# A change to a kernel

A Trainium2 kernel in Tile for eight cores. Each change is traced through the code before it is run; then its result is given, and at the end why.

## The inputs

From the reference program:

~~~python
kernel_name = 'mk_xattn_ffn_d1_seqx_r8_a23d23'
~~~

The reference program's inputs, by name, type and shape, before any split over the cores:

~~~text
x: bfloat16 [32, 64, 128]
ctx_1024: bfloat16 [32, 64, 128]
fside_BxSx3_0: bfloat16 [32, 64, 3]
L0_xattn_Wq: bfloat16 [128, 128]
L0_xattn_bq: bfloat16 [128]
L0_xattn_Wk: bfloat16 [128, 128]
L0_xattn_bk: bfloat16 [128]
L0_xattn_Wv: bfloat16 [128, 128]
L0_xattn_bv: bfloat16 [128]
L0_xattn_Wo: bfloat16 [128, 128]
L0_xattn_bo: bfloat16 [128]
L0_xattn_dist_emb: bfloat16 [33, 16]
L0_ffn_gate_wi: bfloat16 [128, 512]
L0_ffn_gate_bi: bfloat16 [512]
L0_ffn_gate_wo: bfloat16 [512, 128]
L0_ffn_gate_bo: bfloat16 [128]
L0_ffn_exp_wi: bfloat16 [8, 128, 512]
L0_ffn_exp_bi: bfloat16 [8, 512]
L0_ffn_exp_wo: bfloat16 [8, 512, 128]
L0_ffn_exp_bo: bfloat16 [8, 128]
~~~

## The kernel

This version passes the check below.

~~~python
import contextlib
import math
import ml_dtypes
import numpy as np
from concourse import bass, mybir
BF = mybir.dt.bfloat16
F16 = mybir.dt.float16
F32 = mybir.dt.float32
I32 = mybir.dt.int32
ACTF = mybir.ActivationFunctionType
ALU = mybir.AluOpType
AX = mybir.AxisListType
ET = mybir.EngineType
SELU_L = 1.0507009873554805
SELU_A = 1.6732632423543772
NB = 4
L = 64
D = 128
H = 16
HD = 8
E = 8
F = 512
FC = 4
NTOK = NB * L
C = 32
ISQ = 1.0 / math.sqrt(HD)
def input_shard_spec():
    ax = ("core_a", "core_b", "hbm")
    return {
        "x": (ax, None, None),
        "ctx_1024": (ax, None, None),
        "fside_BxSx3_0": (ax, None, None),
    }
def _consts():
    p = np.arange(128)
    thr = ((p % 32) + 1.0) ** 2 * (25.0 / 1024.0)
    h8 = (p[:, None] // HD) % 8 == np.arange(8)[None, :]
    mks = p[:, None] // 32 == np.arange(4)[None, :]
    iota = np.broadcast_to(np.arange(1, C + 1) - 512.0, (128, C))
    return np.concatenate(
        [thr[:, None], -(thr * (1 - 2.0 ** -21))[:, None], mks, h8, iota], axis=1
    ).astype(np.float32)
def bc(ap, axis, n):
    v = ap.unsqueeze(axis)
    shape = list(v.shape)
    shape[axis] = n
    return v.to_broadcast(shape)
def kernel(tc, ins, outs):
    nc = tc.nc
    out = outs[0]
    x, ctx, fs = ins["x"], ins["ctx_1024"], ins["fside_BxSx3_0"]
    de = ins["L0_xattn_dist_emb"]
    colf_d = nc.inline_tensor(_consts(), name="c_colf")
    DVE, ACT, PE, POOL = nc.vector, nc.scalar, nc.tensor, nc.gpsimd
    with (
        tc.sbuf_pool(name="c", bufs=1) as cp,
        tc.sbuf_pool(name="w", bufs=3) as wp,
        tc.psum_pool(name="ps", bufs=4) as pp,
        tc.manual_schedule(),
    ):
        def ct_(shape, dt, name):
            return cp.tile(shape, dt, name=name)
        def bank(name, pool=pp, tag="s"):
            return pool.tile([128, 512], F32, name=name, tag=tag)
        pq = ct_([128, 2, L, 3], BF, "pq")
        pk = ct_([128, 2, 3], BF, "pk")
        xt = ct_([128, 2, D], BF, "xt")
        xp = ct_([128, 2, D], BF, "xp")
        ct = ct_([128, 2, D], BF, "ct")
        colf = ct_([128, 14 + C], F32, "colf")
        Wq, Wk, Wv, Wo = [ct_([D, D], BF, n) for n in ("Wq", "Wk", "Wv", "Wo")]
        emb = ct_([128, 2 * H], BF, "emb")
        bz = ct_([128, 9, D], BF, "bz")
        brow = bz[:, 0:4, :]
        gbo, gbi, ebi, ebo, e0 = [bz[:, 4 + i, :] for i in range(5)]
        gwi = ct_([D, F], BF, "gwi")
        gwo = ct_([D, FC, D], BF, "gwo")
        ewi = ct_([D, E, F], BF, "ewi")
        ewo = ct_([D, E, FC, D], BF, "ewo")
        z = ct_([128, 512], BF, "z")
        DVE.memset(z[:], 0.0)
        DVE.memset(bz[:].rearrange("p a b -> p (a b)"), 0.0)
        DVE.memset(e0[0:1], 1.0)
        e0c = bc(e0, 1, 2)
        bkd = ct_([128, 2, 2, 64], BF, "bkd")
        DVE.memset(bkd[:].rearrange("p a b c -> p (a b c)"), 0.0)
        def pairv(ap):
            return ap[:, :, :].rearrange("b s d -> (b s) d").rearrange("(a p) d -> p a d", p=128)
        fsf = fs[:, :, :].rearrange("b k c -> (b k c)")
        sld, gld = nc.sync.dma_start, nc.gpsimd.dma_start
        n3 = L * 3
        fsb = fsf.rearrange("(a b f) -> b a f", b=2, f=n3)
        pqv = [pq[64 * hb:64 * hb + 64].rearrange("p a k c -> p a (k c)") for hb in range(2)]
        sld(out=pqv[0], in_=bc(fsb[0], 0, 64))
        sld(out=pk[:], in_=fsf.rearrange("(a p c) -> p a c", p=128, c=3))
        sld(out=xt[:], in_=pairv(x))
        sld(out=ct[:], in_=pairv(ctx))
        sld(out=Wk[:], in_=ins["L0_xattn_Wk"][:, :])
        sld(out=Wv[:], in_=ins["L0_xattn_Wv"][:, :])
        sld(out=colf[:], in_=colf_d[:, :])
        sld(out=Wq[:], in_=ins["L0_xattn_Wq"][:, :])
        sld(out=brow[0:1, 0, :], in_=ins["L0_xattn_bq"][:].unsqueeze(0))
        sld(out=Wo[:], in_=ins["L0_xattn_Wo"][:, :])
        sld(out=gwi[:], in_=ins["L0_ffn_gate_wi"][:, :])
        sld(out=gwo[:], in_=ins["L0_ffn_gate_wo"][:, :].rearrange("(c p) h -> p c h", c=FC))
        sld(out=brow[0:1, 3, :], in_=ins["L0_xattn_bo"][:].unsqueeze(0))
        bvb = ct_([128, 1], BF, "bvb")
        bvr = ct_([128, 128], BF, "bvr")
        sld(out=bvb[:], in_=ins["L0_xattn_bv"][:].rearrange("(p o) -> p o", o=1))
        sld(out=gbi[0:FC], in_=ins["L0_ffn_gate_bi"][:].rearrange("(c p) -> c p", c=FC))
        sld(out=gbo[0:1], in_=ins["L0_ffn_gate_bo"][:].unsqueeze(0))
        sld(out=ebi[0:E * FC], in_=ins["L0_ffn_exp_bi"][:, :].rearrange("e (c p) -> (e c) p", c=FC))
        sld(out=ebo[0:E], in_=ins["L0_ffn_exp_bo"][:, :])
        sld(out=xp[:].rearrange("p a d -> p (a d)"), in_=x[:, :, :].rearrange("b s d -> (b s d)").rearrange("(p f) -> p f", p=128))
        for g in range(2):
            e2 = slice(4 * g, 4 * g + 4)
            sld(out=ewi[:, e2, :], in_=ins["L0_ffn_exp_wi"][e2, :, :].rearrange("e h f -> h e f"))
            sld(out=ewo[:, e2], in_=ins["L0_ffn_exp_wo"][e2, :, :].rearrange("e (c p) h -> p e c h", c=FC))
        lna = ct_([128, 1], F32, "lna")
        DVE.memset(lna[:], math.log(SELU_A))
        dummy = ct_([1, 1], F32, "dummy")
        ACT.activation(out=dummy[:], in_=lna[0:1, :], func=ACTF.Exp)
        mhalf = ct_([128, 2], F32, "mhalf")
        DVE.memset(mhalf[:], -0.5)
        vm = ct_([128, NB, 8, 18], F16, "vm")
        QB = ct_([128, 2, 2, 128], F16, "QB")
        DVE.memset(vm[:].rearrange("p a b c -> p (a b c)"), 0.0)
        DVE.memset(QB[:].rearrange("p a b c -> p (a b c)"), 0.0)
        for c in range(2):
            DVE.memset(vm[64 * c:64 * c + 64, :, :, 16 + c], 1.0)
        def heat(tile, n, w=512):
            for _ in range(n):
                PE.matmul(tile[:, 0:w], lhsT=z[:, 0:128], rhs=z[:, 0:w], start=True, stop=True, skip_group_check=True)
        one = ct_([128, 128], BF, "one")
        gld(out=pqv[1], in_=bc(fsb[1], 0, 64))
        POOL.memset(one[:], 1.0)
        id2 = ct_([128, 64], F16, "id2")
        POOL.affine_select(out=id2[:], in_=one[:, 0:64], pattern=[[-1, 64]], compare_op=ALU.is_equal, fill=0.0, base=0, channel_multiplier=1)
        POOL.affine_select(out=id2[:], in_=id2[:], pattern=[[-1, 64]], compare_op=ALU.not_equal, fill=1.0, base=-64, channel_multiplier=1)
        sel_w = ct_([128, L, 32], F16, "sel_w")
        ACT.copy(out=sel_w[:, 32:64], in_=bc(id2[:, 32:64], 2, 32))
        DVE.tensor_copy(out=sel_w[:, 0:32], in_=bc(id2[:, 0:32], 2, 32))
        ident = ct_([128, 128], BF, "ident")
        POOL.affine_select(out=ident[:], in_=one[:], pattern=[[-1, 128]], compare_op=ALU.is_equal, fill=0.0, base=0, channel_multiplier=1)
        gld(out=bkd[0:1], in_=bc(ins["L0_xattn_bk"][:].rearrange("(h f) -> h f", h=2).unsqueeze(0), 2, 2))
        gld(out=emb[:], in_=bass.AP(de[:, :].tensor, 0, [[0, 4], [H, 32], [1, 2 * H]]))
        id16 = ct_([128, 128], F16, "id16")
        POOL.tensor_copy(out=id16[:], in_=ident[:])
        def mm(o, lhsT, rhs, start=False, stop=True):
            PE.matmul(o, lhsT=lhsT, rhs=rhs, start=start, stop=stop, skip_group_check=True)
        warm = bank("warm")
        heat(warm, 8)
        dif = [ct_([128, 3, L], F32, "dif%d" % a) for a in range(2)]
        sq = [ct_([128, 3, L], F32, "sq%d" % a) for a in range(2)]
        for a in range(2):
            DVE.tensor_tensor(out=dif[a][:].rearrange("p c k -> p k c"), in0=pq[:, a], in1=bc(pk[:, a], 1, L), op=ALU.subtract)
            ACT.activation(out=sq[a][:], in_=dif[a][:], func=ACTF.Square)
        mv1 = ct_([128, 2, 2], F32, "mv1")
        rs1 = ct_([128, 2], F32, "rs1")
        st = [wp.tile([128, 6], F32, name="st") for _ in range(2)]
        ve1 = ct_([128, 2], F32, "ve1")
        s2 = [ct_([128, L], F32, "s2%d" % a) for a in range(2)]
        hl = [ct_([128, 2, L], F16, "hl%d" % a) for a in range(2)]
        hs = [ct_([128, L], F16, "hs%d" % a) for a in range(2)]
        def dsum(a, c):
            (DVE, POOL)[a].tensor_tensor(out=s2[a][:], in0=(s2[a][:] if c == 2 else sq[a][:, 0, :]), in1=sq[a][:, c, :], op=ALU.add)
        def dhi(a):
            DVE.tensor_scalar(out=hs[a][64:128], in0=s2[a][64:128], scalar1=30.0, scalar2=None, op0=ALU.min)
            DVE.tensor_scalar(out=hl[a][0:64, 0, :], in0=s2[a][0:64], scalar1=30.0, scalar2=None, op0=ALU.min)
        def dlo(a):
            DVE.scalar_tensor_tensor(out=hl[a][64:128, 1, :], in0=s2[a][64:128], scalar=30.0, in1=hs[a][64:128], op0=ALU.min, op1=ALU.subtract)
            DVE.scalar_tensor_tensor(out=hl[a][64:128, 0, :], in0=s2[a][0:64], scalar=30.0, in1=hl[a][0:64, 0, :], op0=ALU.min, op1=ALU.subtract)
        for i in range(2):
            DVE.bn_stats(out=st[i][:], in_=xt[:, i, :])
        dsum(1, 1)
        dsum(1, 2)
        dsum(0, 1)
        for i in range(2):
            DVE.bn_aggr(out=mv1[:, i, :], in_=st[i][:])
        dsum(0, 2)
        DVE.tensor_scalar(out=ve1[:], in0=mv1[:, :, 1], scalar1=1e-5, scalar2=None, op0=ALU.add)
        POOL.tensor_tensor(out=rs1[:], in0=ve1[:], in1=mhalf[:], op=ALU.pow)
        dhi(0)
        dlo(0)
        dhi(1)
        dlo(1)
        tp = pp.tile([128, 2, 128], BF, name="tp", tag="s")
        for i in range(2):
            PE.transpose(tp[:, i, :], ct[:, i, :], ident[:])
        ctT = ct_([128, NTOK], BF, "ctT")
        ACT.copy(out=ctT[:], in_=tp[:].rearrange("p a b -> p (a b)"))
        psk = bank("psk")
        pskv = psk[:, 0:256].rearrange("p (h n) -> p h n", h=2)
        ctv = ctT[:].rearrange("p (a b k) -> p b a k", a=2, b=2)
        for hh in range(2):
            mm(pskv[:, hh], bkd[:, hh].rearrange("p b f -> p (b f)"), e0, start=(hh == 0))
        for hb in range(2):
            for hh in range(2):
                mm(pskv[64 * hb:64 * hb + 64, hh], Wk[:, 64 * hh:64 * hh + 64], ctv[:, hb])
        kTs = ct_([128, 2, 2, L], F16, "kTs")
        pb_stack = contextlib.ExitStack()
        pb = pb_stack.enter_context(tc.psum_pool(name="pb", bufs=1))
        ACT.copy(out=hl[0][0:64, 1, :], in_=hs[0][64:128])
        ACT.copy(out=kTs[:], in_=psk[:, 0:256].rearrange("p (h a k) -> p h a k", h=2, a=2))
        KM = ct_([128, 8, 2, 2, L], F16, "KM")
        def kmask(eng, h):
            eng.tensor_scalar(out=KM[:, h].rearrange("p a b k -> p (a b k)"), in0=kTs[:].rearrange("p a b k -> p (a b k)"), scalar1=colf[:, 6 + h:7 + h], scalar2=None, op0=ALU.mult)
        embd = ct_([128, H], F32, "embd")
        POOL.tensor_tensor(out=embd[:], in0=emb[:, H:2 * H], in1=emb[:, 0:H], op=ALU.subtract)
        ebD = ct_([128, 4, H], F16, "ebD")
        POOL.tensor_tensor(out=ebD[:], in0=bc(embd[:], 1, 4), in1=bc(colf[:, 2:6], 2, H), op=ALU.mult)
        ebA = ct_([128, 4, H], F16, "ebA")
        sel_tiles = {}
        def sel(st):
            pr, jq = st // 4, st % 4
            ps = pp.tile([128, 4, 128], F32, name="selp", tag="s")
            for jj in range(4):
                j = 4 * jq + jj
                mm(ps[:, jj, :], sel_w[:, 4 * j:4 * j + 4, :].rearrange("p a b -> p (a b)"), hl[pr][:].rearrange("p a b -> p (a b)"), start=True)
            sel_tiles[st] = ps
        oh_tiles = {}
        def step(st, act):
            oh = wp.tile([128, 4, 128], BF, name="oh", bufs=5)
            ps = sel_tiles[st]
            if act:
                ACT.activation(out=oh[:], in_=ps[:], func=ACTF.Sign, bias=colf[:, 1:2])
                oh_tiles[st] = (oh, ebA)
            else:
                DVE.tensor_scalar(out=oh[:], in0=ps[:], scalar1=colf[:, 0:1], scalar2=-0.5, op0=ALU.is_ge, op1=ALU.add)
                oh_tiles[st] = (oh, ebD)
        oT = ct_([128, 2, 128], F16, "oT")
        P = [wp.tile([128, H, L], F16, name="P") for _ in range(2)]
        pT = [wp.tile([128, 8, 128], F16, name="pT") for _ in range(2)]
        with pb_stack:
            psv = pb.tile([128, NB, D], F32, name="psv", tag="S11")
            S = [[pb.tile([128, L, 8], F32, name="S%d%d" % (a, b), tag="S%d%d" % (a, b)) for b in range(2)] for a in range(2)]
            def bias(st):
                pr, jq = st // 4, st % 4
                oh, eb = oh_tiles[st]
                for jj in range(4):
                    j = 4 * jq + jj
                    for hh in range(2):
                        mm(S[pr][hh][:, 4 * j:4 * j + 4, :].rearrange("p k h -> p (k h)"), oh[:, jj, :], eb[:, :, 8 * hh:8 * hh + 8], start=(j == 0), stop=False)
            def scores(pr):
                for hh in range(2):
                    mm(S[pr][hh][:].rearrange("p k h -> p (k h)"), QB[:, hh, pr, :], KM[:, :, hh, pr, :].rearrange("p h k -> p k h"), stop=False)
            nm = {}
            def rowmax(pr, q):
                t = wp.tile([128, 8], BF, name="nm", bufs=4)
                DVE.tensor_reduce(out=t[:], in_=S[pr][q][:].rearrange("p k h -> p h k"), axis=AX.X, op=ALU.max, negate=True)
                nm[pr, q] = t
            def submax(pr, q):
                mm(S[pr][q][:].rearrange("p k h -> p (k h)"), ident[:], bc(nm[pr, q][:], 1, L))
            def expo(pr, q):
                hs_ = slice(8 * q, 8 * q + 8)
                ACT.activation(out=P[pr][:, hs_, :], in_=S[pr][q][:].rearrange("p k h -> p h k"), func=ACTF.Exp)
            def ptrans(pr, q, n):
                b = bank("pt")
                heat(b, n)
                pt = b[:].bitcast(F16)[:, 0:512].rearrange("p (a b) -> p a b", b=128)
                for hp in range(4):
                    h0 = 8 * q + 2 * hp
                    PE.transpose(pt[:, hp, :], P[pr][:, h0:h0 + 2, :].rearrange("p a b -> p (a b)"), id16[:])
                return pt
            def pevac(pr, q, pt, eng):
                eng(out=pT[pr][:, 4 * q:4 * q + 4, :], in_=pt)
            def pvmm(pr, q, po):
                v = po[:, 0:144].rearrange("p (a c) -> p a c", c=18)
                for hp in range(4 * q, 4 * q + 4):
                    for hb in range(2):
                        mm(v[64 * hb:64 * hb + 64, hp, :], pT[pr][:, hp, 64 * hb:64 * hb + 64], vm[:, 2 * pr + hb, hp, :], start=(hp == 0))
            sel(0)
            step(0, True)
            xn = ct_([128, 2, D], F16, "xn")
            for i in range(2):
                DVE.tensor_scalar(out=xn[:, i, :], in0=xt[:, i, :], scalar1=mv1[:, i, 0:1], scalar2=rs1[:, i:i + 1], op0=ALU.subtract, op1=ALU.mult)
            DVE.tensor_scalar(out=ebA[:], in0=ebD[:], scalar1=0.5, scalar2=None, op0=ALU.mult)
            sel(1)
            step(1, False)
            for b in range(NB):
                for c in range(2):
                    mm(psv[64 * c:64 * c + 64, b, :], ctT[:, L * b:L * b + L], Wv[:], start=(b == 0))
            tp = pp.tile([128, 2, 128], F16, name="tp", tag="s")
            for i in range(2):
                PE.transpose(tp[:, i, :], xn[:, i, :], id16[:])
            xnT = ct_([128, NTOK], F16, "xnT")
            ACT.copy(out=xnT[:], in_=tp[:].rearrange("p a b -> p (a b)"))
            ACT.copy(out=hl[1][0:64, 1, :], in_=hs[1][64:128])
            for h in range(2, 6):
                kmask(DVE, h)
            def vcopy(c):
                ACT.copy(
                    out=vm[64 * c:64 * c + 64, :, :, 8 * c:8 * c + 8],
                    in_=psv[64 * c:64 * c + 64].rearrange("p b (hp two d) -> p b hp two d", two=2, d=8)[:, :, :, c, :])
            for h in range(2):
                kmask(POOL, h)
            POOL.tensor_copy(out=bvr[:], in_=bc(bvb[:, 0], 1, 128))
            sel(2)
            step(2, True)
            bias(0)
            psq = bank("psq")
            mm(psq[:, 0:256], Wq[:], xnT[:], start=True)
            mm(psq[:, 0:256], brow[:, 0, :], e0c)
            for h in range(6, 8):
                kmask(DVE, h)
            for hb in range(2):
                for hh in range(2):
                    ACT.activation(
                        out=QB[64 * hb:64 * hb + 64, hh, :, 64 * hb:64 * hb + 64],
                        in_=psq[64 * hh:64 * hh + 64, 0:256].rearrange("p (a b k) -> p b a k", a=2, b=2)[:, hb],
                        func=ACTF.Copy, scale=ISQ)
            vcopy(0)
            vcopy(1)
            sel(3)
            step(3, False)
            bias(1)
            sel(4)
            step(4, True)
            bias(2)
            sel(5)
            step(5, False)
            scores(0)
            sel(6)
            step(6, True)
            bias(3)
            sel(7)
            step(7, True)
            rowmax(0, 0)
            rowmax(0, 1)
            bias(4)
            scores(1)
            bias(5)
            bias(6)
            bias(7)
            submax(0, 0)
            submax(0, 1)
            rowmax(1, 0)
            rowmax(1, 1)
            expo(0, 0)
            expo(0, 1)
            b0 = bank("pt")
            heat(b0, 1)
            submax(1, 0)
            pt0 = ptrans(0, 0, 0)
            submax(1, 1)
            pevac(0, 0, pt0, DVE.tensor_copy)
            expo(1, 0)
            expo(1, 1)
            pt1 = ptrans(0, 1, 0)
            pevac(0, 1, pt1, DVE.tensor_copy)
            pt2 = ptrans(1, 0, 0)
            po0 = bank("po")
            pvmm(0, 0, po0)
            pevac(1, 0, pt2, DVE.tensor_copy)
            pt3 = ptrans(1, 1, 0)
            pvmm(0, 1, po0)
        def attn_rc(v):
            rc = wp.tile([128, 8, 2], F32, name="rc")
            DVE.reciprocal(out=rc[:], in_=v[:, :, 16:18])
            return rc
        def attn_on(v, rc):
            on = wp.tile([128, H, HD], F16, name="on")
            DVE.tensor_tensor(out=on[:].rearrange("p (a c) d -> p a c d", c=2), in0=v[:, :, 0:16].rearrange("p a (c d) -> p a c d", c=2), in1=bc(rc[:], 3, HD), op=ALU.mult)
            return on
        def attn_out(pr, on):
            pst = pp.tile([128, 128], F16, name="pst", tag="s")
            PE.transpose(pst[:], on[:].rearrange("p a b -> p (a b)"), id16[:])
            ACT.copy(out=oT[:, pr, :], in_=pst[:])
        def oproj_pre(pr, n, pool):
            pw = bank("pw", pool, "w")
            heat(pw, n)
            mm(pw[:, 0:128], e0, brow[:, 3, :], start=True)
            mm(pw[:, 0:128], bvr[:], Wo[:])
            mm(pw[:, 0:128], ident[:], xt[:, pr, :])
            return pw
        mv2 = ct_([128, 2, 2], F32, "mv2")
        rs2 = ct_([128, 2], F32, "rs2")
        xc = ct_([128, 2, D], F16, "xc")
        yn = ct_([128, 2, D], F16, "yn")
        ynT = ct_([128, 2, 128], F16, "ynT")
        bos = ct_([128, D], BF, "bos")
        bos8 = ct_([128, D], BF, "bos8")
        wvg = gwi[:].rearrange("p (c f) -> p f c", c=FC)
        def ln2_bn(pr, pw):
            st_ = wp.tile([128, 6], F32, name="st")
            DVE.bn_stats(out=st_[:], in_=pw[:, 0:128])
            return st_
        def ln2_pow(pr):
            ve = wp.tile([128, 1], F32, name="ve")
            DVE.tensor_scalar(out=ve[:], in0=mv2[:, pr, 1:2], scalar1=1e-5, scalar2=None, op0=ALU.add)
            POOL.tensor_tensor(out=rs2[:, pr:pr + 1], in0=ve[:], in1=mhalf[:, 0:1], op=ALU.pow)
        def ln2_center(pr, pw):
            DVE.tensor_scalar(out=xc[:, pr, :], in0=pw[:, 0:128], scalar1=mv2[:, pr, 0:1], scalar2=None, op0=ALU.subtract)
        def ln2_diag(pr):
            dg = wp.tile([128, 128], F16, name="dg")
            DVE.tensor_scalar(out=dg[:], in0=id16[:], scalar1=rs2[:, pr:pr + 1], scalar2=None, op0=ALU.mult)
            return dg
        def ln2_T(pr, dg, n):
            pst = bank("pyn")
            heat(pst, n)
            mm(pst[:, 0:128], xc[:, pr, :], dg[:], start=True)
            ACT.copy(out=ynT[:, pr, :], in_=pst[:, 0:128])
        def ln2_yn(pr):
            POOL.tensor_scalar(out=yn[:, pr, :], in0=xc[:, pr, :], scalar1=rs2[:, pr:pr + 1], scalar2=None, op0=ALU.mult)
        pc = tc.psum_pool(name="pc", bufs=2)
        with pc as pc:
            def gate_pre(pr, n, pool=pc, tag="h"):
                ph = [bank("ph", pool, tag) for _ in range(2)]
                heat(ph[0], n)
                for a in range(2):
                    mm(ph[a][:, 0:256], gbi, bc(ident[:, 2 * a:2 * a + 2], 2, 128), start=True)
                return ph
            def gate_mm(pr, ph):
                for c in range(FC):
                    mm(ph[c // 2][:, 128 * (c % 2):128 * (c % 2) + 128], wvg[:, :, c], ynT[:, pr, :])
            def gate_exp(pr, ph, a):
                ex = wp.tile([128, 256], F16, name="ex2", bufs=4)
                ACT.activation(out=ex[:], in_=ph[a][:, 0:256], func=ACTF.Exp, bias=lna[:])
                return ex
            def gate_relu(pr, ph, a):
                rl = wp.tile([128, 256], F16, name="rl2", bufs=4)
                DVE.tensor_scalar(out=rl[:], in0=ph[a][:, 0:256], scalar1=0.0, scalar2=None, op0=ALU.max)
                return rl
            def gate_em(ex):
                em = wp.tile([128, 256], F16, name="em2", bufs=4)
                DVE.tensor_scalar(out=em[:], in0=ex[:], scalar1=SELU_A, scalar2=-SELU_A, op0=ALU.min, op1=ALU.add)
                return em
            def gate_out(pr, rl, em, n):
                pg = bank("pg")
                heat(pg, n)
                mm(pg[:, 0:128], e0, bos[:], start=True)
                for src, c in [(rl, 2), (rl, 3), (rl, 0), (rl, 1), (em, 0), (em, 1), (em, 2), (em, 3)]:
                    mm(pg[:, 0:128], src[c // 2][:, 128 * (c % 2):128 * (c % 2) + 128], gwo[:, c, :])
                return pg
            POOL.tensor_scalar(out=bos[:], in0=gbo, scalar1=1.0 / SELU_L, scalar2=None, op0=ALU.mult)
            POOL.tensor_scalar(out=bos8[:], in0=ebo, scalar1=1.0 / SELU_L, scalar2=None, op0=ALU.mult)
            v0 = po0[:, 0:144].rearrange("p (a c) -> p a c", c=18)
            DVE.tensor_copy(out=pT[1][:, 4:8, :], in_=pt3)
            rc0 = attn_rc(v0)
            on0 = attn_on(v0, rc0)
            po1 = bank("po")
            pvmm(1, 0, po1)
            pw0 = oproj_pre(0, 0, pc)
            pvmm(1, 1, po1)
            pw1 = oproj_pre(1, 0, pc)
            attn_out(0, on0)
            ph0 = gate_pre(0, 1)
            v1 = po1[:, 0:144].rearrange("p (a c) -> p a c", c=18)
            rc1 = attn_rc(v1)
            on1 = attn_on(v1, rc1)
            mm(pw0[:, 0:128], oT[:, 0, :], Wo[:])
            attn_out(1, on1)
            ph1 = gate_pre(1, 1, pp, "s")
            bn0 = ln2_bn(0, pw0)
            DVE.bn_aggr(out=mv2[:, 0, :], in_=bn0[:])
            ln2_pow(0)
            ln2_center(0, pw0)
            mm(pw1[:, 0:128], oT[:, 1, :], Wo[:])
            bn1 = ln2_bn(1, pw1)
            DVE.bn_aggr(out=mv2[:, 1, :], in_=bn1[:])
            dg0 = ln2_diag(0)
            ln2_pow(1)
            ln2_center(1, pw1)
            ln2_T(0, dg0, 2)
            pe = [bank("pe", pc, "w") for _ in range(2)]
            def pev(g):
                return pe[g][:].rearrange("p (e c s) -> p e c s", e=4, c=FC)
            def pe_bias(g):
                mm(pe[g][:], ebi, bc(ident[:, 16 * g:16 * g + 16], 2, C), start=True)
            gate_mm(0, ph0)
            dg1 = ln2_diag(1)
            ex0a = gate_exp(0, ph0, 0)
            rl0b = gate_relu(0, ph0, 1)
            ln2_T(1, dg1, 0)
            pe_bias(0)
            ex0b = gate_exp(0, ph0, 1)
            rl0a = gate_relu(0, ph0, 0)
            gate_mm(1, ph1)
            pe_bias(1)
            ln2_yn(0)
            ln2_yn(1)
            em0a = gate_em(ex0a)
            ex1a = gate_exp(1, ph1, 0)
            rl1b = gate_relu(1, ph1, 1)
            em0 = (em0a, gate_em(ex0b))
            pg0 = gate_out(0, (rl0a, rl0b), em0, 0)
            ex1b = gate_exp(1, ph1, 1)
            rl1a = gate_relu(1, ph1, 0)
            em1 = (gate_em(ex1a), gate_em(ex1b))
            pg1 = gate_out(1, (rl1a, rl1b), em1, 0)
            mk = ct_([128, 2, E], F16, "mk")
            pos = ct_([128, 2, E], F32, "pos")
            cnt = ct_([1, 1], I32, "cnt")
            Pm = ct_([128, 2, E, C], F16, "Pm")
            PmW = ct_([128, 2, E, C], BF, "PmW")
            we = ct_([128, 2, E], F32, "we")
            m8 = ct_([128, 2, 8], F32, "m8")
            den = ct_([128, 2], F32, "den")
            lg = ct_([128, 2, E], F32, "lg")
            rden = ct_([128, 2], F32, "rden")
            idE = ct_([128, E, C], BF, "idE")
            tri = ct_([128, 128], F16, "tri")
            POOL.affine_select(out=tri[:], in_=one[:], pattern=[[1, 128]], compare_op=ALU.is_ge, fill=0.0, base=0, channel_multiplier=-1)
            POOL.affine_select(out=tri[:], in_=tri[:], pattern=[[1, 128]], compare_op=ALU.not_equal, fill=-511.0, base=0, channel_multiplier=-1)
            POOL.tensor_copy(out=idE[:], in_=bc(ident[:, 0:E], 2, C))
            def route_mask(i, pg):
                DVE.max(out=m8[:, i, :], in_=pg[:, 0:128])
                DVE.tensor_scalar(out=mk[:, i, :], in0=pg[:, 0:E], scalar1=m8[:, i, 1:2], scalar2=None, op0=ALU.is_ge)
            def route_pos(i):
                ppos = bank("ppos")
                mm(ppos[:, 0:E], tri[:], mk[:, i, :], start=True)
                if i == 1:
                    mm(ppos[:, 0:E], one[:], mk[:, 0, :])
                return ppos
            def route_slots(i, ppos):
                DVE.tensor_tensor(out=Pm[:, i], in0=bc(colf[:, 14:14 + C], 1, E), in1=bc(ppos[:, 0:E], 2, C), op=ALU.is_equal)
            def route_w(i, pg):
                DVE.tensor_tensor(out=den[:, i:i + 1], in0=m8[:, i, 0:1], in1=m8[:, i, 1:2], op=ALU.add)
                DVE.reciprocal(out=rden[:, i:i + 1], in_=den[:, i:i + 1])
                DVE.tensor_scalar(out=we[:, i, :], in0=lg[:, i, :], scalar1=rden[:, i:i + 1], scalar2=SELU_L, op0=ALU.mult, op1=ALU.mult)
                POOL.tensor_tensor(out=PmW[:, i], in0=Pm[:, i], in1=bc(we[:, i, :], 2, C), op=ALU.mult)
            route_mask(0, pg0)
            ppos0 = route_pos(0)
            route_mask(1, pg1)
            for i, pg in enumerate((pg0, pg1)):
                ACT.copy(out=lg[:, i, :], in_=pg[:, 0:E])
            ppos1 = route_pos(1)
            pcnt = bank("pcnt")
            for i in range(2):
                mm(pcnt[:, 0:E], one[:], mk[:, i, :], start=(i == 0))
            route_slots(0, ppos0)
            py = []
            oTp = oT[:].rearrange("p a t -> p (a t)").rearrange("p (t two) -> p two t", two=2)
            for i in range(2):
                t = bank("py", pc, "h")
                mm(t[:, 0:128], e0, brow[:, 3, :], start=True)
                mm(t[:, 0:128], bvr[:], Wo[:])
                mm(t[:, 0:128], ident[:], xp[:, i, :])
                mm(t[:, 0:128], oTp[:, i, :], Wo[:])
                py.append(t)
            pxg = [bank("pxg") for _ in range(2)]
            for g in range(2):
                mm(pxg[g][:, 0:128], yn[:, 0, :], Pm[:, 0, 4 * g:4 * g + 4, :].rearrange("p e s -> p (e s)"), start=True)
            route_slots(1, ppos1)
            DVE.tensor_reduce(out=cnt[:], in_=pcnt[0:1, 0:E], axis=AX.X, op=ALU.max)
            for g in range(2):
                mm(pxg[g][:, 0:128], yn[:, 1, :], Pm[:, 1, 4 * g:4 * g + 4, :].rearrange("p e s -> p (e s)"))
            xg = ct_([128, 2, 4, C], F16, "xg")
            ACT.copy(out=pos[:, 0, :], in_=ppos0[:, 0:E])
            ACT.copy(out=pos[:, 1, :], in_=ppos1[:, 0:E])
            DVE.tensor_copy(out=xg[:, 0].rearrange("p a b -> p (a b)"), in_=pxg[0][:, 0:128])
            ACT.copy(out=xg[:, 1].rearrange("p a b -> p (a b)"), in_=pxg[1][:, 0:128])
            route_w(0, pg0)
            route_w(1, pg1)
            pog = [bank("pog") for _ in range(2)]
            def pog_start(g):
                heat(pog[g], 1)
                mm(pog[g][:, 0:128], idE[:, 4 * g:4 * g + 4, :].rearrange("p a b -> p (a b)"), bos8[:], start=True)
            pog_start(0)
            for g in range(2):
                for e4 in range(4):
                    e = 4 * g + e4
                    wv = ewi[:, e, :].rearrange("p (c f) -> p f c", c=FC)
                    for c in range(FC):
                        mm(pev(g)[:, e4, c, :], wv[:, :, c], xg[:, g, e4, :])
            pog_start(1)
            def ffn2(g, h, last):
                hv = h[:].rearrange("p (e c s) -> p e c s", e=4, c=FC)
                for e4 in range(4):
                    e = 4 * g + e4
                    for c in range(FC):
                        mm(pog[g][32 * e4:32 * e4 + 32, 0:128], hv[:, e4, c, :], ewo[:, e, c, :])
            ex, em, rl = [[wp.tile([128, 512], F16, name=n + "e", bufs=2) for _ in range(2)] for n in ("ex", "em", "rl")]
            ACT.activation(out=ex[0][:], in_=pe[0][:], func=ACTF.Exp, bias=lna[:])
            DVE.tensor_scalar(out=rl[1][:], in0=pe[1][:], scalar1=0.0, scalar2=None, op0=ALU.max)
            ACT.activation(out=rl[0][:], in_=pe[0][:], func=ACTF.Relu)
            ACT.activation(out=ex[1][:], in_=pe[1][:], func=ACTF.Exp, bias=lna[:])
            over = nc.values_load(cnt[0:1, 0:1], min_val=0, max_val=NTOK, skip_runtime_bounds_check_because="a count of at most 256 tokens, used in one comparison only")
            DVE.tensor_scalar(out=em[0][:], in0=ex[0][:], scalar1=SELU_A, scalar2=-SELU_A, op0=ALU.min, op1=ALU.add)
            DVE.tensor_scalar(out=em[1][:], in0=ex[1][:], scalar1=SELU_A, scalar2=-SELU_A, op0=ALU.min, op1=ALU.add)
            pmt = pp.tile([128, 2, 2, 128], BF, name="pmt", tag="s")
            for i in range(2):
                for g in range(2):
                    PE.transpose(pmt[:, g, i, :], PmW[:, i, 4 * g:4 * g + 4, :].rearrange("p e s -> p (e s)"), ident[:])
            PmT = ct_([128, 2, NTOK], BF, "PmT")
            ACT.copy(out=PmT[:], in_=pmt[:].rearrange("p g i t -> p g (i t)"))
            og = ct_([128, 2, D], F16, "og")
            ffn2(1, rl[1], False)
            ffn2(0, rl[0], False)
            ffn2(0, em[0], True)
            ffn2(1, em[1], True)
            DVE.tensor_copy(out=og[:, 0, :], in_=pog[0][:, 0:128])
            ACT.copy(out=og[:, 1, :], in_=pog[1][:, 0:128])
            PmT2, og2 = ct_([128, 2, NTOK], BF, "PmT2"), ct_([128, 2, D], F16, "og2")
            with tc.If(over > C):
                with tc.For_i(C, over, C):
                    DVE.tensor_scalar(out=pos[:], in0=pos[:], scalar1=-float(C), scalar2=None, op0=ALU.add)
                    DVE.tensor_tensor(
                        out=Pm[:], in0=bc(bc(colf[:, 14:14 + C], 1, E), 1, 2), in1=bc(pos[:], 3, C), op=ALU.is_equal)
                    DVE.tensor_tensor(out=PmW[:], in0=Pm[:], in1=bc(we[:], 3, C), op=ALU.mult)
                    for g in range(2):
                        for i in range(2):
                            mm(pe[g][:, 0:128], yn[:, i, :], Pm[:, i, 4 * g:4 * g + 4, :].rearrange("p e s -> p (e s)"), start=(i == 0))
                        DVE.tensor_copy(out=xg[:, g].rearrange("p a b -> p (a b)"), in_=pe[g][:, 0:128])
                    for i in range(2):
                        for g in range(2):
                            PE.transpose(pmt[:, g, i, :], PmW[:, i, 4 * g:4 * g + 4, :].rearrange("p e s -> p (e s)"), ident[:])
                    DVE.tensor_copy(out=PmT2[:], in_=pmt[:].rearrange("p g i t -> p g (i t)"))
                    for g in range(2):
                        mm(pe[g][:], ebi, bc(ident[:, 16 * g:16 * g + 16], 2, C), start=True)
                        for e4 in range(4):
                            e = 4 * g + e4
                            wv = ewi[:, e, :].rearrange("p (c f) -> p c f", c=FC)
                            for c in range(FC):
                                mm(pev(g)[:, e4, c, :], wv[:, c, :], xg[:, g, e4, :])
                        ACT.activation(out=ex[g][:], in_=pe[g][:], func=ACTF.Exp, bias=lna[:])
                        DVE.tensor_scalar(out=em[g][:], in0=ex[g][:], scalar1=SELU_A, scalar2=-SELU_A, op0=ALU.min, op1=ALU.add)
                        DVE.scalar_tensor_tensor(out=rl[g][:], in0=pe[g][:], scalar=0.0, in1=em[g][:], op0=ALU.max, op1=ALU.add)
                        mm(pog[g][:, 0:128], idE[:, 4 * g:4 * g + 4, :].rearrange("p a b -> p (a b)"), bos8[:], start=True)
                        ffn2(g, rl[g], True)
                        DVE.tensor_copy(out=og2[:, g, :], in_=pog[g][:, 0:128])
                        for i in range(2):
                            mm(py[i][:, 0:128], PmT2[:, g, :].rearrange("p (t two) -> p two t", two=2)[:, i, :], og2[:, g, :])
            for g in range(2):
                for i in range(2):
                    mm(py[i][:, 0:128], PmT[:, g, :].rearrange("p (t two) -> p two t", two=2)[:, i, :], og[:, g, :])
            y = ct_([128, 2 * D], BF, "y")
            DVE.tensor_copy(out=y[:, 0:D], in_=py[0][:, 0:128])
            ACT.copy(out=y[:, D:2 * D], in_=py[1][:, 0:128])
        every = ct_([128, 8, 2 * D], BF, "every")
        ov = out[:, :, :].rearrange("b s d -> (b s d)").rearrange("(r p f) -> p r f", r=8, p=128)
        parts = [slice(a, b) for a, b in ((0, 28), (28, 66), (66, 104), (104, 128))]
        with tc.collective(replica_groups=[list(range(8))], shared_outs=[every[:]], sems=len(parts)) as cc:
            for k, p in enumerate(parts):
                cc.remote_dma_broadcast_einops(every[p], y[p], remote_sem=cc.sems[k], repeat="R p f -> S p R f")
            for k, p in enumerate(parts):
                cc.wait_inc(cc.sems[k], 16, acquire=[every[p]])
                nc.sync.dma_start(out=ov[p], in_=every[p])
~~~

## The check

Each version is built for the chip and then run in the instruction-level simulator with its race detector on. The run must end, and the outputs must be finite and agree with the reference within bounds. A version can fail by a data race, a semaphore race, a deadlock, NaN or inf, wrong values, a read of memory that it has not written, or a refusal by the build. The simulator fills memory that was never written with NaN and refuses most reads of bytes that still belong to an earlier tile. Tile gives a tile its slot at its first write; tiles of one tag take their slots in the order in which the code first writes them, while other ready work may be reordered; a deadlock over slots is found when the kernel is built. The race detector takes semaphore waits and drains, with what follows from them, as order. Queue order serves between TensorE's matmuls and transposes, except in the row-tile case below; on another engine it does not order a compute instruction's write after an earlier compute instruction's read, whatever the distance. It also counts as data races, when nothing orders them, two engines on one PSUM bank and 32-partition quadrant, reads included; two matmuls from different row tiles of one tiling mode into one bank and quadrant; and two Pool instructions in which different Q7 cores both read or both write the same 16 partitions, the cores being counted from each operand's start partition. A wait on an engine's compute instruction covers its earlier compute instructions. Most reads of SBUF or PSUM bytes last written under another tensor's name are refused, padding included.

## Change 1, to the kernel above

~~~diff
--- before.py
+++ after.py
@@ -514,17 +514,17 @@
                 return ppos
             def route_slots(i, ppos):
                 DVE.tensor_tensor(out=Pm[:, i], in0=bc(colf[:, 14:14 + C], 1, E), in1=bc(ppos[:, 0:E], 2, C), op=ALU.is_equal)
-            def route_w(i, pg):
-                DVE.tensor_tensor(out=den[:, i:i + 1], in0=m8[:, i, 0:1], in1=m8[:, i, 1:2], op=ALU.add)
-                DVE.reciprocal(out=rden[:, i:i + 1], in_=den[:, i:i + 1])
-                DVE.tensor_scalar(out=we[:, i, :], in0=lg[:, i, :], scalar1=rden[:, i:i + 1], scalar2=SELU_L, op0=ALU.mult, op1=ALU.mult)
-                POOL.tensor_tensor(out=PmW[:, i], in0=Pm[:, i], in1=bc(we[:, i, :], 2, C), op=ALU.mult)
+            def route_w(i):
+                POOL.tensor_scalar(out=we[:, i, :], in0=lg[:, i, :], scalar1=den[:, i:i + 1], scalar2=SELU_L, op0=ALU.divide, op1=ALU.mult)
             route_mask(0, pg0)
             ppos0 = route_pos(0)
             route_mask(1, pg1)
             for i, pg in enumerate((pg0, pg1)):
                 ACT.copy(out=lg[:, i, :], in_=pg[:, 0:E])
             ppos1 = route_pos(1)
+            POOL.tensor_tensor(out=den[:], in0=m8[:, :, 0], in1=m8[:, :, 1], op=ALU.add)
+            route_w(0)
+            route_w(1)
             pcnt = bank("pcnt")
             for i in range(2):
                 mm(pcnt[:, 0:E], one[:], mk[:, i, :], start=(i == 0))
@@ -550,8 +550,8 @@
             ACT.copy(out=pos[:, 1, :], in_=ppos1[:, 0:E])
             DVE.tensor_copy(out=xg[:, 0].rearrange("p a b -> p (a b)"), in_=pxg[0][:, 0:128])
             ACT.copy(out=xg[:, 1].rearrange("p a b -> p (a b)"), in_=pxg[1][:, 0:128])
-            route_w(0, pg0)
-            route_w(1, pg1)
+            for i in range(2):
+                POOL.tensor_tensor(out=PmW[:, i], in0=Pm[:, i], in1=bc(we[:, i, :], 2, C), op=ALU.mult)
             pog = [bank("pog") for _ in range(2)]
             def pog_start(g):
                 heat(pog[g], 1)
~~~

### Trace

1. The diff, hunk by hunk.
   - Hunk 1: `route_w(i, pg)` loses its DVE add, DVE reciprocal, DVE scaling and Pool multiply. The new `route_w(i)` is a single Pool `tensor_scalar` over `lg[:, i, :]`, with `den[:, i:i+1]` as pointer scalar, an immediate `SELU_L`, and ops divide then mult, into `we[:, i, :]`.
   - Hunk 1, later lines: a Pool `tensor_tensor` add writes `den[:]` ([128,2] F32) from `m8[:, :, 0]` and `m8[:, :, 1]`. Both `route_w` calls move ahead of `pcnt`.
   - Hunk 2: the two old calls become two Pool multiplies into `PmW[:, i]`. `rden` stays allocated and unused.

2. Operands of the `den` add. `m8` is `ct_([128, 2, 8], F32)`, in SBUF, so `m8[:, :, 0]` is [128,2] with element step 8; `den[:]` is [128,2]. Shapes agree. No PSUM operand is involved, which matters because GpSimd cannot reach PSUM. The stride of 32 bytes costs speed only. Legal.

3. Who writes `m8`? `DVE.max(out=m8[:, i, :], in_=pg[:, 0:128])` in `route_mask(0, pg0)` and `route_mask(1, pg1)`. Both calls stand before the new add in the code, so all 16 columns are written and Tile records DVE-to-Pool dependencies on both. `manual_schedule` leaves the printed order in place, and no hand-written semaphore touches these tiles. The read is ordered.

4. Operands of the division. `lg` is F32 SBUF, `den[:, i:i+1]` is F32 [128,1], `we` is F32. `lg` is written by `ACT.copy(out=lg[:, i, :], in_=pg[:, 0:E])` for i = 0 and 1, above the calls. Is divide as a first op on Pool with a pointer scalar accepted? The Trainium skill does not say which ALU ops GpSimd's tensor_scalar takes. The code shows Pool doing `op=ALU.pow` in `tensor_tensor` and `tensor_scalar` with a pointer scalar: `POOL.tensor_scalar(out=yn..., scalar1=rs2[:, pr:pr + 1], ..., op0=ALU.mult)`. Only the divide itself is new; some build risk remains.

5. Value. Formerly we = lg * (1/den) * SELU_L; now (lg / den) * SELU_L. With operand order in0 op scalar1, as in `op0=ALU.subtract` with `scalar1=mv1` (x minus mean), this is lg over den. The same number to rounding. Nothing new threatens the denominator: the same two maxima are added, so a zero is no likelier than before.

6. Pool to Pool through SBUF. The `den` add is followed directly by a Pool read of `den`, then `we` is read by the later multiplies. Do different Q7 cores cross? All operands start at partition 0 and span 128, so core k touches 16k..16k+15 in each instruction. Within a core, the next instruction starts after its share of the previous one is finished; in addition Tile emits the semaphores for the RAW dependence. For `we[:, 0]` and `we[:, 1]`, columns are disjoint and the cores' partitions identical, so the Pool-pair rule is not met. Closed by the full-width `[128, ...]` shapes.

7. `PmW` multiplies. `Pm[:, i]` is F16 [128,8,32], `bc(we[:, i, :], 2, C)` is F32 [128,8,32], output BF: identical to the removed line. `Pm` is written by `route_slots(0, ppos0)` and `route_slots(1, ppos1)`, both earlier. Readers of `PmW` are the transposes into `pmt`, after.

8. Does moving reads earlier break a PSUM slot? `pg0`, `pg1`, `ppos0`, `ppos1` and later `pcnt`, `pxg`, `pog` share tag "s" with 4 buffers. `pg` parameters were unused in the old `route_w` body, which read `lg`, so the releases of `pg0` and `pg1` are unchanged: last reads are the ACT copies to `lg`. Order of first writes: pg0, pg1, ppos0, ppos1, pcnt, pxg x2, pog x2. `pcnt` takes pg0's slot after mask 0 and the `lg` copy; pxg[0] takes pg1's; pxg[1] takes ppos0's, which needs `ACT.copy(out=pos[:, 0, :], in_=ppos0...)`.

9. That last point could be a cycle: pxg[1]'s first matmul is written above the `pos` copy. The ACT queue before that copy holds only the `lg` copies, which depend on pg alone, and the copy does not depend on pxg. Pool's new instructions wait on DVE and ACT work that never waits on Pool there. The DVE queue loses instructions between the xg copy and `rl[1]`, and nothing waits on those. No cycle arises from the change.

10. The loop inside `tc.If`. It reads `we[:]` on DVE via `bc(we[:], 3, C)` and rewrites `PmW`; `we` is fully written by both `route_w` calls, and Tile adds the Pool-to-DVE waits. `rden` is never written and never read now, so an unplaced tile is harmless: a slot is given at first write.

11. Weighing. No ordering, slot or value fault appears. The riskiest access is Pool's read of `den` and `lg` in the divide; the `den` add and the `lg` copies above it close the data side. What stays open is whether Pool accepts `ALU.divide`, so a refusal by the build is the main alternative. The forecast is a pass.

Verdict before the run: it passes the check (chance of passing: 83 in 100).

### Result

The version was refused by the build.

~~~text
AssertionError: tensor_scalar on nc.gpsimd: op0=divide and op1=mult must each be one of bypass, add, subtract, mult, max, min, is_equal, is_gt, is_ge, is_le, is_lt, the Pool engine's TENSOR_SCALAR op set (neuron-cc: NCC_IXCG966 "Instruction engine check failed (Pool)"; a bit-vector op pair is a Vector-engine-only form there, NCC_IBIR766). not_equal and the bit-vector ops run on nc.vector.tensor_scalar; divide, pow, mod and abs_max on neither engine's tensor_scalar
~~~

## Trying a fix

Step 4 left this open, and the message settles it: in `route_w`, Pool's `tensor_scalar` has `op0=ALU.divide`, outside the named op set, while `op1=ALU.mult` is inside it. No other printed Pool `tensor_scalar` divides. The repair supplies a reciprocal, which `DVE.reciprocal` already computed, and a Pool multiply.

~~~diff
--- before.py
+++ after.py
@@ -516,5 +516,5 @@
                 DVE.tensor_tensor(out=Pm[:, i], in0=bc(colf[:, 14:14 + C], 1, E), in1=bc(ppos[:, 0:E], 2, C), op=ALU.is_equal)
             def route_w(i):
-                POOL.tensor_scalar(out=we[:, i, :], in0=lg[:, i, :], scalar1=den[:, i:i + 1], scalar2=SELU_L, op0=ALU.divide, op1=ALU.mult)
+                POOL.tensor_scalar(out=we[:, i, :], in0=lg[:, i, :], scalar1=rden[:, i:i + 1], scalar2=SELU_L, op0=ALU.mult, op1=ALU.mult)
             route_mask(0, pg0)
             ppos0 = route_pos(0)
@@ -524,4 +524,5 @@
             ppos1 = route_pos(1)
             POOL.tensor_tensor(out=den[:], in0=m8[:, :, 0], in1=m8[:, :, 1], op=ALU.add)
+            DVE.reciprocal(out=rden[:], in_=den[:])
             route_w(0)
             route_w(1)
~~~

Both ops of the Pool instruction are now in the listed set, and the arithmetic is that of the kernel before the change. One DVE reciprocal fills both columns of `rden`; Tile orders it after the Pool add and before the Pool multiplies. The add needs only `m8`, so the new wait closes no cycle. The main remaining risk is a fault that the refusal hid, such as in the pointer and immediate pair on Pool. That is unlikely. Chance of passing: 91 in 100.

The patched version passed the check.

The run confirms that Pool takes `op0=ALU.mult` and `op1=ALU.mult` with `rden` as pointer scalar and `SELU_L` as immediate, and that the values and order pass; the patched version was not run on a chip. The patch cures the fault for the check. It gives up a weight computation wholly on Pool: one `DVE.reciprocal` stands between the add and the two scalings, which stay on Pool and early.

## Why change 1 failed

Each op of a Pool `tensor_scalar` has to be in that instruction's own set, a rule that the message itself states. It bars the divide from the Vector engine's form too, so moving the line to `DVE` would not have helped. Before the change the line stood on `DVE` as two multiplies, by `rden` and by `SELU_L`, after a separate `DVE.reciprocal`, so no divide was ever asked for.

On a chip. The build refuses this version, so no program exists and nothing reaches a chip.

The trace in hindsight. Step 4 reached the right line and asked whether Pool accepts divide in `tensor_scalar`, then left it open, and step 11 still forecast a pass. It leaned on `op=ALU.pow`, but that stands in `tensor_tensor` (`POOL.tensor_tensor(out=rs1[:], ..., op=ALU.pow)`). The message lists `pow` among the ops refused by `tensor_scalar` on both engines, so one instruction form gave no licence for the other.

The step's "Only the divide itself is new" was also false. Every Pool `tensor_scalar` in the passing kernel has `scalar2=None`, so a second op was new there too. The patched version keeps that second op as `mult` and passes, so the divide alone was the fault. The passing kernel has no divide anywhere and spells its division as `DVE.reciprocal` plus a multiply, a hint rather than proof.

Steps 6 and 8 hold: the Q7 cores keep to their own partitions, and the order for the tag "s" is right from `pg0` to `pog`. `pmt` follows in the same tag and does not alter it.

To carry over. When an op moves to Pool's `tensor_scalar`, check each of `op0` and `op1` against the op set of that instruction on that engine. An op seen in Pool's `tensor_tensor`, such as `pow`, does not show that `tensor_scalar` takes it.
